# A change to a kernel

A Trainium2 kernel in raw Bass for eight cores. Each change is traced through the code before it is run; then its result is given, and at the end why.

## The inputs

The reference program's inputs, by name, type and shape, before any split over the cores:

~~~text
x: float32 [64, 64, 256]
ctx_2048: float32 [64, 64, 256]
L0_xattn_ln_w: float32 [256]
L0_xattn_ln_b: float32 [256]
L0_xattn_wq: float32 [2048, 256]
L0_xattn_wq_scale: float32 []
L0_xattn_q_in_scale: float32 [256]
L0_xattn_wqx: float32 [2048, 256]
L0_xattn_wqx_scale: float32 []
L0_xattn_qx_in_scale: float32 [256]
L0_xattn_wk: float32 [1024, 256]
L0_xattn_wk_scale: float32 []
L0_xattn_k_in_scale: float32 [256]
L0_xattn_wv: float32 [1024, 256]
L0_xattn_wv_scale: float32 []
L0_xattn_v_in_scale: float32 [256]
L0_xattn_w_kv_x: float32 [2048, 256]
L0_xattn_qln_w: float32 [128]
L0_xattn_qln_b: float32 [128]
L0_xattn_kln_w: float32 [128]
L0_xattn_kln_b: float32 [128]
L0_xattn_qxln_w: float32 [128]
L0_xattn_qxln_b: float32 [128]
L0_xattn_kxln_w: float32 [128]
L0_xattn_kxln_b: float32 [128]
L0_xattn_wproj: float32 [256, 4096]
L0_xattn_proj_w_scale: float32 []
L0_xattn_proj_in_scale: float32 []
L0_xattn_proj_smooth: float32 [4096]
L0_ffn_gate_w: float32 [8, 256]
L0_ffn_w1: float32 [8, 256, 176]
L0_ffn_w3: float32 [8, 256, 176]
L0_ffn_w2: float32 [8, 176, 256]
L0_ffn_sw1: float32 [256, 352]
L0_ffn_sw3: float32 [256, 352]
L0_ffn_sw2: float32 [352, 256]
~~~

## The kernel

This version passes the check below. Parts that the changes do not touch are left out, as marked.

~~~python
from contextlib import ExitStack
import concourse.bass as bass
from concourse import mybir
F32 = mybir.dt.float32
F16 = mybir.dt.float16
BF16 = mybir.dt.bfloat16
U16 = mybir.dt.uint16
ALU = mybir.AluOpType
ACT = mybir.ActivationFunctionType
AX = mybir.AxisListType
P = 128
H = 256
KC = H // P
NH, G = 16, 8
E, I, SI = 8, 176, 352
NE = E + SI // I
FI = NE * I
NU = -(-FI // 256)
NB = -(-FI // 512)
BLK = 512
CORES = 8
TILES = 32 // CORES
QUADS = 4 * TILES
EPS = 1e-5
FP8_MAX = 448.0
SCALE = float(P) ** -0.5
FP8_MIN_NORMAL = 2.0 ** -6
ROUND3 = 24.0
V_IN, V_LNW, V_LNB = 0, 8, 10
V_QLN, V_KLN, V_QXLN, V_KXLN = 12, 14, 16, 18
V_SMOOTH, V_WS, V_PW, V_PI = 20, 52, 56, 57
NV = 58
TQ, TK, TV, TX = range(4)
ATTN_COLS = 6144
QKV_AT = {TQ: 0, TK: 2048, TV: 3072, TX: 4096}
UP_AT = {(0, "mid"): (0,), (1, "early"): (1,), (1, "mid"): (2,), (1, "late"): (3,), (2, "early"): (4,), (2, "mid"): (5,),
         (3, "early"): (6,)}
DOWN_AT = {(1, "early"): (0,), (1, "mid"): (1,), (1, "late"): (2,), (2, "early"): (3,), (2, "mid"): (4,), (3, "early"): (5,),
           (3, "end"): (6,)}
UP_AT_DRAIN = {(0, "mid"): (0,), (0, "late"): (1,), (1, "fill"): (2,), (1, "mid"): (3,), (1, "late"): (4,), (2, "early"): (5,), (2, "late"): (6,)}
GATE_AT_DRAIN = {(0, "mid"): (0,), (1, "early"): (1,), (1, "mid"): (2,), (1, "late"): (3,), (2, "early"): (4,), (3, "early"): (5, 6)}
TANH_AT_DRAIN = {(0, "mid"): (0,), (1, "early"): (1,), (1, "mid"): (2,), (1, "late"): (3,), (2, "early"): (4,), (2, "mid"): (5,), (3, "early"): (6,)}
DOWN_AT_DRAIN = {(1, "late"): (0,), (2, "early"): (1,), (2, "late"): (2, 3), (3, "end"): (4, 5)}
UP_AT_LAST = {(0, "early"): (0, 1), (0, "mid"): (2,), (0, "late"): (3,), (1, "early"): (4,), (1, "mid"): (5,), (1, "late"): (6,)}
TANH_AT_LAST = UP_AT_LAST
GATE_AT_LAST = {(0, "early"): (0,), (0, "mid"): (1, 2), (0, "late"): (3,), (1, "early"): (4,), (1, "mid"): (5,), (1, "late"): (6,)}
DOWN_AT_LAST = {(1, "early"): (0, 1), (1, "mid"): (2,), (1, "late"): (3,), (2, "late"): (4,), (3, "end"): (5, 6)}
DEPTH = 4
def back(t, j, d):
    return t + (j - d) // 4, (j - d) % 4
def bass_xattn_moe(nc, x, cond, wqT, wkT, wvT, wqxT, wkvT, wprojT, w1T, w3T, w2, gateT, vecs, in_rows, out):
    es = ExitStack()
    with es:
        def sb(name, shape, dt=F32):
            return es.enter_context(nc.sbuf_tensor(name, shape, dt))
        def sem(name):
            return es.enter_context(nc.semaphore(name))
        w_attn = sb("w_attn", [P, KC, ATTN_COLS], F16)
        w_kv = sb("w_kv", [P, KC, 2048])
        w_proj = sb("w_proj", [P, 32, H], BF16)
        w_up = sb("w_up", [P, 2, KC, 256 * NU])
        w_down = sb("w_down", [P, 2 * NU, H])
        w_gate = sb("w_gate", [P, KC, E])
        vec = sb("vec", [P, NV])
        ident = sb("ident", [P, P])
        ident16 = sb("ident16", [P, P], BF16)
        expert_rows = sb("expert_rows", [P, 2 * NU * P], BF16)
        tri = sb("tri", [P, E, E])
        minus_half = sb("minus_half", [P, 12])
# ... lines 70 to 106 left out
        ex = sb("ex", [P, 8, 64])
        rsum = sb("rsum", [P, 8])
        rinv = sb("rinv", [P, 8])
        probs = sb("probs", [P, 4, P])
        pT = sb("pT", [P, 4, 2, P])
        cat = sb("cat", [P, 8, P], BF16)
        catm = sb("catm", [P, 8, P], BF16)
        catq = sb("catq", [P, 8, P], BF16)
        x1 = sb("x1", [P, H])
        x1keep = sb("x1keep", [P, H])
        f_stat = sb("f_stat", [P, 6])
        f_mv = sb("f_mv", [P, 2])
        f_r = sb("f_r", [P, 1])
        xn = sb("xn", [P, H])
        xnT = sb("xnT", [P, 2, KC, P])
        g_col = sb("g_col", [P, 8])
        g_sh = sb("g_sh", [P, E])
        g_ex = sb("g_ex", [P, E])
        g_sc = sb("g_sc", [P, E])
        g_gt = sb("g_gt", [P, E, E])
        g_eq = sb("g_eq", [P, E, E])
        g_rank = sb("g_rank", [P, E])
        g_sel = sb("g_sel", [P, E])
        comb = sb("comb", [P, E])
        rest = sb("rest", [P, E])
        comb3 = sb("comb3", [P, 4, 32], BF16)
        combT = sb("combT", [P, P], BF16)
        combs = sb("combs", [P, 2 * NU, P])
        th = sb("th", [P, DEPTH, 2, P])
        gu = sb("gu", [P, DEPTH, 2, P])
        act_ff = sb("act_ff", [P, DEPTH, 2, P])
        yout = sb("yout", [P, H])
        bank = [es.enter_context(nc.psum_tensor(f"bank{i}", [P, 512], F32)) for i in range(8)]
        P_BANK, T_BANK, S_BANK, V_BANK, H_BANK, Y_BANK = (0, 1), (2, 3), 4, 5, 6, 7
        s_vec, s_wd, s_wg = sem("vec_in"), sem("wdown_in"), sem("wgate_in")
        s_attn = [sem(f"wattn_in{j}") for j in range(4)]
        s_wkv = [sem(f"wkv_in{j}") for j in range(2)]
        s_wp = [sem(f"wproj_in{j}") for j in range(4)]
        s_up = sem("wup_in")
        s_rows = sem("scale_rows_in")
        const_step = sem("const_step")
        tab_step = sem("tab_step")
        pad_zeroed = sem("pad_zeroed")
        apart = sem("apart")
        x_in, c_in, r_in, out_sent = sem("x_in"), sem("cond_in"), sem("res_in"), sem("out_sent")
        z_transposed, c_transposed = sem("z_transposed"), sem("cond_transposed")
        proj_done, qk_transposed, scores_done = sem("proj_done"), sem("qk_transposed"), sem("scores_done")
        p_transposed, pv_done, o_done = sem("p_transposed"), sem("pv_done"), sem("o_done")
        xn_transposed, gate_done, comb_transposed = sem("xn_transposed"), sem("gate_done"), sem("comb_transposed")
        spread_done, up_done, down_done = sem("spread_done"), sem("up_done"), sem("down_done")
        zT_ready, condT_ready, raw_ready, v_ready = sem("zT_ready"), sem("condT_ready"), sem("raw_ready"), sem("v_ready")
        qkT_ready, exp_done, pT_ready, cat_scaled = sem("qkT_ready"), sem("exp_done"), sem("pT_ready"), sem("cat_scaled")
        xnT_ready, gexp_done, combT_ready = sem("xnT_ready"), sem("gate_exp_done"), sem("combT_ready")
        combs_ready, tanh_done = sem("combs_ready"), sem("tanh_done")
        first_in = sem("first_in")
        ln1_step, xqkv_step, xx_step = sem("ln1_step"), sem("xqkv_step"), sem("xx_step")
        stats_done, soft_step, quant_step = sem("stats_done"), sem("soft_step"), sem("quant_step")
        xhat_ready, xhat_act, xhat_pool = sem("xhat_ready"), sem("xhat_act"), sem("xhat_pool")
        o_added, ln2_step, gate_step = sem("o_added"), sem("ln2_step"), sem("gate_step")
        gated, out_ready, comb3_ready = sem("gated"), sem("out_ready"), sem("comb3_ready")
        ln1_pow, ln2_pow, rstd_step, p_ready = sem("ln1_pow"), sem("ln2_pow"), sem("rstd_step"), sem("p_ready")
        x1_kept, act_ready = sem("x1_kept"), sem("act_ready")
        def by(per, t, k):
            return max(0, min(per * t + k, per * TILES))
        def has(t, j=0):
            return 0 <= 4 * t + j < QUADS
        def ffn(t):
            return 0 <= t < TILES
        def in_drain(f):
            return f >= TILES - 2
        def last_tile(f):
            return f == TILES - 1
        def ups(f, j, place):
            if not ffn(f):
                return ()
            return (UP_AT_LAST if last_tile(f) else UP_AT_DRAIN if in_drain(f) else UP_AT).get((j, place), ())
        def gates(f, j, place):
            if not ffn(f):
                return ()
            return (GATE_AT_LAST if last_tile(f) else GATE_AT_DRAIN if in_drain(f) else UP_AT).get((j, place), ())
        def tanhs(f, j, place):
            if not ffn(f):
                return ()
            return (TANH_AT_LAST if last_tile(f) else TANH_AT_DRAIN if in_drain(f) else UP_AT).get((j, place), ())
        def earlier(u):
            return u + DEPTH * ((NU - 1 - u) // DEPTH)
        def downs(f, j, place):
            if not ffn(f):
                return ()
            return (DOWN_AT_LAST if last_tile(f) else DOWN_AT_DRAIN if in_drain(f) else DOWN_AT).get((j, place), ())
        def values_bank(t, half):
            return bank[Y_BANK if half and t < 2 else V_BANK]
        def logits(f):
            return bank[S_BANK][:, 0:E] if last_tile(f) else bank[H_BANK][:, 256:256 + E]
        def up_bank(f, u):
            banks = (V_BANK, P_BANK[1], P_BANK[0], H_BANK) if last_tile(f) else (H_BANK, *P_BANK) if in_drain(f) else (H_BANK,)
            return bank[banks[u % len(banks)]]
        def run(eng, step):
            for j in (0, 1, 2, 3):
                step(-1, j)
            for t in range(TILES + 2):
                for j in range(4):
                    step(t, j)
        def spread_to(f, q, a, b):
            where = (T_BANK[0], S_BANK, T_BANK[1], T_BANK[0]) if last_tile(f) else (T_BANK[0], Y_BANK, T_BANK[0], T_BANK[0])
            return bank[where[q]][:, P * a:P * b]
        block = es.enter_context(nc.Block())
        @block.sync
        def _(sp):
            sp.dma_start(xin[:, :], x[0:P, :]).then_inc(x_in, 16)
            sp.dma_start(scale_rows[:, :, :], in_rows.rearrange("p (a n) -> p a n", a=4)).then_inc(s_rows, 16)
            sp.dma_start(vec[:, :], vecs).then_inc(s_vec, 16)
            def load_kv(h):
                for c0 in (512 * h, 1024 + 512 * h):
                    sp.dma_start(w_kv[:, :, c0:c0 + BLK], wkvT[:, c0:c0 + BLK].rearrange("(c p) n -> p c n", p=P))\
                      .then_inc(s_wkv[h], 16)
            sp.dma_start(cin[:, :], cond[0:P, :]).then_inc(c_in, 16)
            sp.dma_start(xres[:, :], x[0:P, :]).then_inc(r_in, 16)
            def next_input(t):
                sp.wait_ge(ln1_step, by(6, t, 3))
                sp.dma_start(xin[:, :], x[bass.ts(t + 1, P), :]).then_inc(x_in, 16)
            def condition(t):
                sp.wait_ge(c_transposed, by(1, t - 1, 1))
                sp.dma_start(cin[:, :], cond[bass.ts(t, P), :]).then_inc(c_in, 16)
            def residual(t):
                sp.wait_ge(o_added, by(4, t - 1, 4))
                sp.dma_start(xres[:, :], x[bass.ts(t, P), :]).then_inc(r_in, 16)
            def tile_loads(t):
                if t < TILES:
                    condition(t)
                if t < TILES - 1:
                    next_input(t)
                if t < TILES:
                    residual(t)
                sp.wait_ge(out_ready, by(1, t - 2, 1))
                sp.dma_start(out[bass.ts(t - 2, P), :], yout[:, :]).then_inc(out_sent, 16)
            next_input(0)
            sp.wait_ge(s_attn[0], 48)
            sp.wait_ge(s_attn[1], 48)
            load_kv(0)
            load_kv(1)
            condition(1)
            sp.dma_start(w_gate[:, :, :], gateT.rearrange("(c p) n -> p c n", p=P)).then_inc(s_wg, 16)
            for w, src in enumerate((w1T, w3T)):
                sp.dma_start(w_up[:, w, :, 0:FI], src.rearrange("(c p) n -> p c n", p=P)).then_inc(s_up, 16)
            next_input(1)
            full = FI // P
            sp.dma_start(w_down[:, 0:full, :], w2[0:full * P, :].rearrange("(c p) n -> p c n", p=P)).then_inc(s_wd, 16)
            sp.dma_start(w_down[0:FI - full * P, full, :], w2[full * P:FI, :]).then_inc(s_wd, 16)
            residual(1)
            for t in range(2, TILES + 2):
                tile_loads(t)
            sp.wait_ge(out_sent, 16 * TILES)
        @block.gpsimd
        def _(pool):
            done = [0]
            def made(instruction):
                instruction.then_inc(const_step, 1)
                done[0] += 1
                pool.wait_ge(const_step, done[0])
            def load_attn(j, ty, src, c0, n):
                at = QKV_AT[ty] + c0
                pool.dma_start(w_attn[:, :, at:at + n], src[:, c0:c0 + n].rearrange("(c p) n -> p c n", p=P))\
                    .then_inc(s_attn[j], 16)
            def load_self(h):
                load_attn(h, TQ, wqT, 1024 * h, 1024)
                load_attn(h, TK, wkT, 512 * h, 512)
                load_attn(h, TV, wvT, 512 * h, 512)
            def load_proj(j):
                pool.dma_start(w_proj[:, 8 * j:8 * j + 8, :], wprojT[1024 * j:1024 * j + 1024, :]
                               .rearrange("(c p) n -> p c n", p=P)).then_inc(s_wp[j], 16)
            made(pool.memset(minus_half[:, :], -0.5))
            load_attn(0, TK, wkT, 0, 512)
            load_attn(0, TQ, wqT, 0, 1024)
            def identity(m):
                made(pool.memset(m[:, :], 0.0))
                made(pool.affine_select(out=m[:, :], in_=m[:, :], compare_op=ALU.not_equal, fill=1.0, base=0,
                                        pattern=[[-1, P]], channel_multiplier=1))
            identity(ident)
            load_attn(0, TV, wvT, 0, 512)
            def expert_band(q):
                rows = expert_rows[32 * q:32 * q + 32, :]
                made(pool.affine_select(out=rows, in_=rows, compare_op=ALU.is_ge, fill=0.0, base=0,
                                        pattern=[[1, 2 * NU * P]], channel_multiplier=-I))
                made(pool.affine_select(out=rows, in_=rows, compare_op=ALU.is_ge, fill=0.0, base=I - 1,
                                        pattern=[[-1, 2 * NU * P]], channel_multiplier=I))
            def setup_later(t, j):
                if (t, j) == (-1, 0):
                    made(pool.memset(eps_head[:, :, :], P * EPS))
                if (t, j) == (-1, 1):
                    load_self(1)
                if (t, j) == (-1, 2):
                    load_attn(2, TX, wqxT, 0, 1024)
                    load_attn(3, TX, wqxT, 1024, 1024)
                if (t, j) == (0, 0):
                    made(pool.memset(pT[:, :, :, :], 0.0))
                if (t, j) == (0, 1):
                    load_proj(0)
                    load_proj(1)
                if (t, j) == (0, 2):
                    load_proj(2)
                    load_proj(3)
                if (t, j) == (0, 3):
                    made(pool.memset(expert_rows[:, :], 1.0))
                    expert_band(0)
                if (t, j) == (1, 0):
                    pool.wait_ge(ln1_pow, by(4, t + 1, 2))
                    identity(ident16)
                    expert_band(1)
                if (t, j) == (1, 1):
                    pool.wait_ge(ln1_pow, by(4, t + 1, 4))
                    expert_band(2)
                if (t, j) == (1, 2):
                    made(pool.memset(tri[:, :, :], 1.0))
                    pool.wait_ge(p_ready, by(4, t, j))
                    made(pool.affine_select(out=tri[:, :, :], in_=tri[:, :, :], compare_op=ALU.is_ge, fill=0.0, base=-1,
                                            pattern=[[1, E], [-1, E]], channel_multiplier=0))
                    made(pool.memset(comb3[:, :, :], 0.0))
                    made(pool.memset(comb3[:, 0, E:NE], 0.5))
            def power(s, dst, src, per, t, k):
                pool.tensor_scalar(dst, src, 1.0, EPS, ALU.mult, ALU.add).then_inc(s, 1)
                pool.wait_ge(s, by(per, t, k + 1))
                pool.tensor_tensor(dst, dst, minus_half[:, 0:1], ALU.pow).then_inc(s, 1)
            def step(t, j):
                def weigh(place):
                    f = t - 2
                    for u in gates(f, j, place):
                        pool.wait_ge(gated, by(14, f, 2 * u + 2))
                        pool.wait_ge(combs_ready, by(NB, f, u // 2 + 1))
                        if u >= DEPTH:
                            pool.wait_ge(down_done, by(NU, f, u - DEPTH + 1))
                        else:
                            pool.wait_ge(down_done, by(NU, f - 1, earlier(u) + 1))
                        pool.tensor_tensor(act_ff[:, u % DEPTH, :, :], gu[:, u % DEPTH, :, :], combs[:, 2 * u:2 * u + 2, :],
                                           ALU.mult).then_inc(act_ready, 1)
                if ffn(t - 1) and j == 3:
                    pool.wait_ge(ln2_step, by(3, t - 1, 2))
                    pool.sem_inc(apart, 1)
                    power(ln2_pow, f_r[:, :], f_mv[:, 1:2], 2, t - 1, 0)
                if j > 0:
                    weigh("early")
                if has(t, j):
                    b = j % 2
                    me, mo = stats[:, b, :, 1], stats[:, b, :, 4]
                    pool.wait_ge(stats_done, by(4, t, j + 1))
                    t2, j2 = back(t, j, 2)
                    pool.wait_ge(xhat_ready, by(4, t2, j2 + 1))
                    pool.wait_ge(xhat_act, by(4, t2, j2 + 1))
                    k = 11 * j
                    pool.tensor_tensor(st_a[:, :], stats[:, b, :, 2], stats[:, b, :, 5], ALU.add).then_inc(rstd_step, 1)
                    pool.tensor_tensor(st_b[:, :], me, mo, ALU.subtract).then_inc(rstd_step, 1)
                    pool.tensor_tensor(minus_mean[:, b, :], me, mo, ALU.add).then_inc(rstd_step, 1)
                    pool.wait_ge(rstd_step, by(44, t, k + 1))
                    pool.tensor_tensor(st_a[:, :], st_a[:, :], eps_head[:, j, :], ALU.add).then_inc(rstd_step, 1)
                    pool.wait_ge(rstd_step, by(44, t, k + 2))
                    pool.tensor_tensor(st_b[:, :], st_b[:, :], st_b[:, :], ALU.mult).then_inc(rstd_step, 1)
# ... lines 363 to 391 left out
                if has(t + 1) and j == 0:
                    pool.wait_ge(ln1_step, by(6, t + 1, 2))
                    pool.sem_inc(apart, 1)
                    power(ln1_pow, ln_r[:, :], ln_mv[:, 1:2], 4, t + 1, 0)
                if has(t + 1) and j == 1:
                    pool.wait_ge(ln1_step, by(6, t + 1, 5))
                    pool.sem_inc(apart, 1)
                    power(ln1_pow, ln_r[:, :], ln_mv[:, 1:2], 4, t + 1, 2)
                if ffn(t - 1) and not last_tile(t - 1) and j == 3:
                    pool.wait_ge(o_added, by(4, t - 1, 4))
# ... lines 402 to 407 left out
        def _(act):
            act.wait_ge(const_step, 1)
            act.activation(g_ex[:, :], minus_half[:, 0:E], ACT.Exp)
            act.wait_ge(tab_step, 3)
            def step(t, j):
# ... lines 413 to 416 left out
                def evac_T(blk):
                    ln = (V_KXLN if cross1 else V_KLN) if blk == 0 else (V_QXLN if cross1 else V_QLN)
                    act.wait_ge(qk_transposed, by(12, t1, 3 * j1 + blk + 1))
                    if blk == 0:
                        act.wait_ge(scores_done, by(4, t2, j2 + 1))
                    tb = T_BANK[blk % 2]
                    act.activation(qkT[:, 4 * blk:4 * blk + 4, :].rearrange("p a b -> p (a b)"), bank[tb][:, :],
                                   ACT.Identity, scale=ln_scale[:, (ln - V_QLN) // 2:(ln - V_QLN) // 2 + 1],
                                   bias=vec[:, ln + 1:ln + 2]).then_inc(qkT_ready, 1)
                def evac_raw(blk):
                    act.wait_ge(proj_done, by(16, t, 4 * j + blk + 1))
                    act.wait_ge(qk_transposed, by(12, t2, 3 * j2 + blk + 1))
                    act.activation(raw[:, b, 4 * blk:4 * blk + 4, :].rearrange("p a b -> p (a b)"),
                                   bank[P_BANK[blk % 2]][:, :], ACT.Copy).then_inc(raw_ready, 1)
                def evac_values():
                    if not has(t, j):
                        return
                    act.wait_ge(proj_done, by(16, t, 4 * j + 4))
                    act.wait_ge(pv_done, by(8, t - 1, 2 * j + 2))
                    sc = sigma[:, TV:TV + 1] if j < 2 else 1.0
                    act.activation(vals[:, j, :], bank[P_BANK[1]][:, :], ACT.Copy, scale=sc).then_inc(v_ready, 1)
                def spread_out(q):
                    if q == 0:
                        act.wait_ge(act_ready, by(NU, t - 3, NU))
                    n = min(4, 2 * NU - 4 * q)
                    act.wait_ge(spread_done, by(NB, t - 2, q + 1))
                    act.activation(combs[:, 4 * q:4 * q + n, :].rearrange("p c n -> p (c n)"),
                                   spread_to(t - 2, q, 0, n), ACT.Copy).then_inc(combs_ready, 1)
                def scale_cat(half):
                    if not has(t2, j2):
                        return
                    act.wait_ge(pv_done, by(8, t2, 2 * j2 + half + 1))
                    t3, j3 = back(t, j, 3)
                    act.wait_ge(quant_step, by(20, t3, 5 * j3 + 5))
                    for i in range(4):
                        lc = 4 * half + i
                        last = act.activation(cat[:, lc, :], values_bank(t, half)[:, i * P:i * P + P], ACT.Copy,
                                              scale=inv_smooth[:, 8 * j2 + lc:8 * j2 + lc + 1])
                    last.then_inc(cat_scaled, 1)
                def tanh(place):
                    f = t - 2
                    for u in tanhs(f, j, place):
                        act.wait_ge(up_done, by(NU, f, u + 1))
                        if u >= DEPTH:
                            act.wait_ge(gated, by(14, f, 2 * (u - DEPTH) + 1))
                        else:
                            act.wait_ge(gated, by(14, f - 1, 2 * earlier(u) + 1))
                        act.activation(th[:, u % DEPTH, :, :].rearrange("p c n -> p (c n)"), up_bank(f, u)[:, 0:256], ACT.Tanh,
                                       scale=0.5).then_inc(tanh_done, 1)
# ... lines 466 to 480 left out
                if ffn(t - 1) and j == 3:
                    act.wait_ge(xn_transposed, by(1, t - 1, 1))
                    act.wait_ge(up_done, by(NU, t - 3, NU))
                    act.activation(xnT[:, (t - 1) % 2, :, :].rearrange("p c n -> p (c n)"), bank[T_BANK[0]][:, 0:H],
                                   ACT.Copy).then_inc(xnT_ready, 1)
# ... lines 486 to 502 left out
                    act.wait_ge(proj_done, by(16, t - 1, 16))
                    act.activation(condT[:, :, :].rearrange("p c n -> p (c n)"), bank[T_BANK[0]][:, 0:H],
                                   ACT.Copy).then_inc(condT_ready, 1)
                if j == 0:
                    scale_cat(0)
                if ffn(t - 2) and j == 0:
                    act.wait_ge(comb_transposed, by(1, t - 2, 1))
                    act.wait_ge(spread_done, by(NB, t - 3, NB))
                    act.activation(combT[:, :], bank[T_BANK[1]][:, 0:64].bitcast(BF16), ACT.Copy).then_inc(combT_ready, 1)
                if has(t1, j1):
                    act.wait_ge(soft_step, by(16, t1, 4 * j1 + 2))
                    act.wait_ge(p_ready, by(4, t2, j2 + 1))
                    act.activation(ex[:, :, :], shifted[:, :, :], ACT.Exp, scale=SCALE).then_inc(exp_done, 1)
                if j > 0:
                    evac_values()
                if j > 0:
                    scale_cat(0)
                if last_tile(t - 2) and j == 0:
                    spread_out(0)
                    spread_out(1)
                    spread_out(2)
                tanh("mid")
                if ffn(t - 2) and not last_tile(t - 2) and j == 0:
                    spread_out(0)
                if j == 0:
                    evac_values()
                if ffn(t - 1) and j == 3:
                    act.wait_ge(gate_step, by(17, t - 1, 2))
                    act.activation(g_ex[:, :], g_sh[:, :], ACT.Exp).then_inc(gexp_done, 1)
                if ffn(t - 2) and not last_tile(t - 2) and j == 1:
                    spread_out(2)
                if ffn(t - 2) and j == (1 if last_tile(t - 2) else 2):
                    spread_out(3)
                if has(t, j):
                    act.wait_ge(rstd_step, by(44, t, 11 * j + 11))
                    for h in range(4, 8):
                        last = act.activation(raw[:, b, h, :], raw[:, b, h, :], ACT.Identity, scale=rstd[:, b, h:h + 1],
                                              bias=shift[:, b, h:h + 1])
                    last.then_inc(xhat_act, 1)
                scale_cat(1)
                tanh("late")
            run(act, step)
        @block.vector
        def _(dve):
            dve.memset(w_up[:, :, :, FI:256 * NU], 0.0).then_inc(pad_zeroed, 1)
            dve.memset(w_down[96:128, 2 * NU - 1, :], 0.0).then_inc(pad_zeroed, 1)
            in_scales = vec[:, V_IN:V_IN + 8].rearrange("p (a c) -> p a c", c=KC)
            def peaks():
                dve.wait_ge(s_rows, 16)
                dve.tensor_reduce(in_peak[:, :], scale_rows[:, :, :], AX.X, ALU.max, apply_absolute_value=True).then_inc(tab_step, 1)
            def tables():
                dve.wait_ge(tab_step, 1)
                dve.tensor_scalar(in_peak[:, :], in_peak[:, :], 1e-30, None, ALU.max).then_inc(tab_step, 1)
                dve.wait_ge(s_vec, 16)
                dve.reciprocal(inv_in[:, :], vec[:, V_IN:V_IN + 8])
                dve.reciprocal(inv_smooth[:, :], vec[:, V_SMOOTH:V_SMOOTH + 32])
                dve.tensor_scalar(ln_scale[:, :], vec[:, V_QLN:V_QLN + 8:2], float(P) ** 0.5, None, ALU.mult)
                dve.tensor_tensor(out_scale[:, :], vec[:, V_PW:V_PW + 1], vec[:, V_PI:V_PI + 1], ALU.mult).then_inc(tab_step, 1)
                dve.wait_ge(tab_step, 3)
                dve.reciprocal(in_unit[:, :], in_peak[:, :])
                dve.tensor_tensor(sigma[:, :], in_peak[:, :], vec[:, V_WS:V_WS + 4], ALU.mult).then_inc(tab_step, 1)
                dve.wait_ge(tab_step, 4)
                dve.tensor_tensor(in_factor[:, :, :], in_scales, in_unit[:, :].unsqueeze(2).broadcast_to([P, 4, KC]), ALU.mult)
                dve.reciprocal(isig[:, :], sigma[:, :]).then_inc(tab_step, 1)
                dve.wait_ge(tab_step, 5)
                dve.scalar_tensor_tensor(eps_ty[:, :], isig[:, :], P * EPS, isig[:, :], ALU.mult, ALU.mult)\
                   .then_inc(tab_step, 1)
                dve.wait_ge(tab_step, 6)
                dve.wait_ge(const_step, 4)
                for h0, h1, jj, ty in ((0, 4, 0, TK), (4, 12, 0, TQ), (4, 12, 2, TX)):
                    last = dve.tensor_copy(eps_head[:, jj:jj + 2, h0:h1],
                                           eps_ty[:, ty:ty + 1].unsqueeze(2).broadcast_to([P, 2, h1 - h0]))
                last.then_inc(tab_step, 1)
            def norm_stats(s, per, t, k, src, stat, mv):
                dve.bn_stats(stat[:, :], src[:, :]).then_inc(s, 1)
                dve.wait_ge(s, by(per, t, k + 1))
                dve.sem_inc(apart, 1)
                dve.bn_aggr(mv[:, :], stat[:, :]).then_inc(s, 1)
            def split_input(s, t, tys, k=0):
                def hi():
                    dve.wait_ge(s, by(8, t, k + 6))
                    if s is xqkv_step:
                        dve.wait_ge(proj_done, by(16, t - 1, 8))
                    else:
                        dve.wait_ge(proj_done, by(16, t - 1, 16))
                    for ty in tys:
                        for c in range(KC):
                            last = dve.tensor_scalar(xp[:, ty, 0, c, :], xq[:, ty, c, :], in_factor[:, ty, c:c + 1], None,
                                                     ALU.mult)
                    last.then_inc(s, 1)
                def lo():
                    dve.wait_ge(s, by(8, t, k + 7))
                    for ty in tys:
                        for c in range(KC):
                            last = dve.scalar_tensor_tensor(xp[:, ty, 1, c, :], xq[:, ty, c, :], in_factor[:, ty, c:c + 1],
                                                            xp[:, ty, 0, c, :], ALU.mult, ALU.subtract)
                    last.then_inc(s, 1)
                return hi, lo
            def quantise(s, t, src, mask, dst, per, k, wait_dst):
                def clip():
                    dve.tensor_scalar(src, src, FP8_MAX, -FP8_MAX, ALU.min, ALU.max).then_inc(s, 1)
                def binade():
                    dve.wait_ge(s, by(per, t, k + 1))
                    dve.tensor_scalar(mask.bitcast(U16), src.bitcast(U16), 0x7F80, None, ALU.bitwise_and).then_inc(s, 1)
                def magic():
                    dve.wait_ge(s, by(per, t, k + 2))
                    dve.tensor_scalar(mask, mask, FP8_MIN_NORMAL, ROUND3, ALU.max, ALU.mult).then_inc(s, 1)
                def push():
                    dve.wait_ge(s, by(per, t, k + 3))
                    dve.tensor_tensor(src, src, mask, ALU.add).then_inc(s, 1)
                def pull():
                    dve.wait_ge(s, by(per, t, k + 4))
                    wait_dst()
                    dve.tensor_tensor(dst, src, mask, ALU.subtract).then_inc(s, 1)
                return clip, binade, magic, push, pull
            def step(t, j):
# ... lines 619 to 623 left out
                def nothing():
                    return None
# ... lines 626 to 632 left out
                def head_stats(blk):
                    if not has(t, j):
                        return
                    dve.wait_ge(raw_ready, by(12, t, 3 * j + blk + 1))
                    if blk == 0:
                        dve.wait_ge(rstd_step, by(44, t2, 11 * j2 + 11))
                    for h in range(4 * blk, 4 * blk + 4):
                        last = dve.bn_stats(stats[:, b, h, :], raw[:, b, h, :])
                    if blk == 2:
                        last.then_inc(stats_done, 1)
                def normalise():
                    if not has(t, j):
                        return
                    dve.wait_ge(rstd_step, by(44, t, 11 * j + 9))
                    for h in range(4):
                        last = dve.tensor_scalar(raw[:, b, h, :], raw[:, b, h, :], minus_mean[:, b, h:h + 1], rstd[:, b, h:h + 1],
                                                 ALU.add, ALU.mult)
                    last.then_inc(xhat_ready, 1)
                def finish(f):
                    dve.wait_ge(down_done, by(NU, f, NU))
                    if not last_tile(f):
                        dve.wait_ge(x1_kept, by(1, f, 1))
                    dve.wait_ge(out_sent, by(16, f - 1, 16))
                    dve.tensor_tensor(yout[:, :], bank[Y_BANK][:, 0:H], (x1 if last_tile(f) else x1keep)[:, :], ALU.add)\
                       .then_inc(out_ready, 1)
# ... lines 658 to 663 left out
                def gate_unit(place):
                    fu = t - 2
                    for u in gates(fu, j, place):
                        dve.wait_ge(tanh_done, by(NU, fu, u + 1))
                        if u >= DEPTH:
                            dve.wait_ge(act_ready, by(NU, fu, u - DEPTH + 1))
                        else:
                            dve.wait_ge(act_ready, by(NU, fu - 1, earlier(u) + 1))
                        gated_u = gu[:, u % DEPTH, :, :].rearrange(flat)
                        dve.scalar_tensor_tensor(gated_u, th[:, u % DEPTH, :, :].rearrange(flat), 1.0, up_bank(fu, u)[:, 0:256],
                                                 ALU.add, ALU.mult).then_inc(gated, 1)
                        dve.wait_ge(gated, by(14, fu, 2 * u + 1))
                        dve.tensor_tensor(gated_u, gated_u, up_bank(fu, u)[:, 256:512], ALU.mult).then_inc(gated, 1)
                def scaled_input(ty):
                    for c in range(KC):
                        last = dve.tensor_scalar(xs[:, ty, c, :], zT[:, c, :], inv_in[:, 2 * ty + c:2 * ty + c + 1], None, ALU.mult)
                    return last
                xclip = xbinade = xmagic = xpush = xpull = xhi = xlo = nothing
                def first_inputs():
                    for i, ty in enumerate((TK, TQ, TV)):
                        scaled_input(ty).then_inc(first_in, 1)
                        dve.wait_ge(first_in, 8 * i + 1)
                        for part in quantise(first_in, 0, xs[:, ty].rearrange(flat), xm[:, ty].rearrange(flat),
                                             xq[:, ty].rearrange(flat), 8, 8 * i + 1, nothing):
                            part()
                        for part in split_input(first_in, 0, (ty,), 8 * i):
                            part()
                    dve.wait_ge(first_in, 24)
                    dve.sem_inc(xqkv_step, 8)
                if has(t) and has(t + 1) and j == 2:
                    whole = "p a b c -> p (a b c)"
                    xclip, xbinade, xmagic, xpush, xpull = quantise(
                        xqkv_step, t + 1, xs[:, 0:3].rearrange(whole), xm[:, 0:3].rearrange(whole),
                        xq[:, 0:3].rearrange(whole), 8, 1, nothing)
                if has(t) and j == 0:
                    xclip, xbinade, xmagic, xpush, xpull = quantise(
                        xx_step, t, xs[:, 3].rearrange(flat), xm[:, 3].rearrange(flat),
                        xq[:, 3].rearrange(flat), 8, 1, nothing)
                    xhi, xlo = split_input(xx_step, t, (TX,))
                yhi = ylo = nothing
                if has(t) and has(t + 1) and j == 3:
                    yhi, ylo = split_input(xqkv_step, t + 1, (TQ, TK, TV))
                due = ffn(t - 2) and j == 0
                def rank_greater():
                    if due:
                        dve.wait_ge(gate_step, by(17, t - 2, 5))
                        dve.tensor_tensor(g_gt[:, :, :], sc_f, sc_e, ALU.is_gt).then_inc(gate_step, 1)
                def rank_equal():
                    if due:
                        dve.tensor_tensor(g_eq[:, :, :], sc_f, sc_e, ALU.is_equal).then_inc(gate_step, 1)
                def rank_before():
                    if due:
                        dve.wait_ge(const_step, 18)
                        dve.wait_ge(gate_step, by(17, t - 2, 7))
                        dve.tensor_tensor(g_eq[:, :, :], g_eq[:, :, :], tri[:, :, :], ALU.mult).then_inc(gate_step, 1)
                def rank_ahead():
                    if due:
                        dve.wait_ge(gate_step, by(17, t - 2, 8))
                        dve.tensor_tensor(g_gt[:, :, :], g_gt[:, :, :], g_eq[:, :, :], ALU.add).then_inc(gate_step, 1)
                def rank_sum():
                    if due:
                        dve.wait_ge(gate_step, by(17, t - 2, 9))
                        dve.tensor_reduce(g_rank[:, :], g_gt[:, :, :], AX.X, ALU.add).then_inc(gate_step, 1)
                def select():
                    if due:
                        dve.wait_ge(gate_step, by(17, t - 2, 10))
                        dve.scalar_tensor_tensor(g_sel[:, :], g_rank[:, :], 1.5, g_sc[:, :], ALU.is_lt,
                                                 ALU.mult).then_inc(gate_step, 1)
                def select_sum():
                    if due:
                        dve.wait_ge(gate_step, by(17, t - 2, 11))
                        dve.tensor_reduce(g_col[:, 3:4], g_sel[:, :], AX.X, ALU.add).then_inc(gate_step, 1)
                def select_inverse():
                    if due:
                        dve.wait_ge(gate_step, by(17, t - 2, 12))
                        dve.reciprocal(g_col[:, 4:5], g_col[:, 3:4]).then_inc(gate_step, 1)
                def weights():
                    if due:
                        dve.wait_ge(gate_step, by(17, t - 2, 13))
                        dve.tensor_scalar(comb[:, :], g_sel[:, :], g_col[:, 4:5], 0.5, ALU.mult, ALU.mult).then_inc(gate_step, 1)
                def weights_high():
                    if due:
                        dve.wait_ge(gate_step, by(17, t - 2, 14))
                        dve.wait_ge(comb_transposed, by(1, t - 3, 1))
                        dve.tensor_copy(comb3[:, 0, 0:E], comb[:, :]).then_inc(gate_step, 1)
                def weights_rest():
                    if due:
                        dve.wait_ge(gate_step, by(17, t - 2, 15))
                        dve.tensor_tensor(rest[:, :], comb[:, :], comb3[:, 0, 0:E], ALU.subtract).then_inc(gate_step, 1)
                def weights_middle():
                    if due:
                        dve.wait_ge(gate_step, by(17, t - 2, 16))
                        dve.tensor_copy(comb3[:, 1, 0:E], rest[:, :]).then_inc(gate_step, 1)
                def weights_low():
                    if due:
                        dve.wait_ge(gate_step, by(17, t - 2, 17))
                        dve.tensor_tensor(comb3[:, 2, 0:E], rest[:, :], comb3[:, 1, 0:E], ALU.subtract).then_inc(comb3_ready, 1)
# ... lines 761 to 785 left out
                if has(t + 1) and j == 1:
                    dve.wait_ge(ln1_pow, by(4, t + 1, 2))
                    dve.tensor_scalar(yln[:, :], xin[:, :], ln_mv[:, 0:1], ln_r[:, :], ALU.subtract, ALU.mult).then_inc(ln1_step, 1)
                if has(t + 1) and j == 2:
                    dve.wait_ge(ln1_pow, by(4, t + 1, 4))
                    dve.wait_ge(z_transposed, by(1, t, 1))
                    dve.tensor_scalar(zln[:, :], yln[:, :], ln_mv[:, 0:1], ln_r[:, :], ALU.subtract, ALU.mult).then_inc(ln1_step, 1)
# ... lines 793 to 818 left out
                if has(t + 1) and j == 0:
                    dve.wait_ge(x_in, by(16, t + 1, 16))
                    dve.wait_ge(ln1_pow, by(4, t, 3))
                    dve.wait_ge(ln1_step, by(6, t, 6))
                    norm_stats(ln1_step, 6, t + 1, 0, xin, ln_stat, ln_mv)
# ... lines 824 to 898 left out
        def _(pe):
            pe.wait_ge(const_step, 3)
            def transposes(dst, src, n):
                for i in range(n):
                    last = nc.tensor.transpose(bank[dst][:, i * P:i * P + P], src(i), ident[:, :])
                return last
            def step(t, j):
# ... lines 906 to 936 left out
                def project(blk):
                    if blk == 0:
                        pe.wait_ge(raw_ready, by(12, t1, 3 * j1 + 3))
                        if j == 0 and t == 0:
                            pe.wait_ge(first_in, 8)
                        elif j == 0:
                            pe.wait_ge(xqkv_step, by(8, t, 8))
                        if j == 2:
                            pe.wait_ge(condT_ready, by(1, t, 1))
                        if t == 0 and cross:
                            pe.wait_ge(s_wkv[j - 2], 32)
                        elif t == 0:
                            pe.wait_ge(s_attn[j], 48)
                    elif blk == 1:
                        if (t, j) == (0, 0):
                            pe.wait_ge(first_in, 16)
                        if j == 2:
                            pe.wait_ge(xx_step, by(8, t, 8))
                        if t == 0 and cross:
                            pe.wait_ge(s_attn[j], 16)
                        pe.wait_ge(v_ready, by(4, t1, j1 + 1))
                    else:
                        pe.wait_ge(raw_ready, by(12, t, 3 * j + blk - 1))
                    if (t, j, blk) == (0, 0, 3):
                        pe.wait_ge(first_in, 24)
                    dst = bank[P_BANK[blk % 2]][:, :]
                    if cross and blk in (0, 3):
                        c0 = (1024 if blk == 3 else 0) + 512 * (j % 2)
                        for c in range(KC):
                            last = nc.tensor.matmul(dst, condT[:, c, :], w_kv[:, c, c0:c0 + BLK],
                                                    start=(c == 0), stop=(c == KC - 1))
                    else:
                        h = j % 2
                        ty, c0 = {0: (TK, 512 * h), 3: (TV, 512 * h)}.get(blk, (TX if cross else TQ, 1024 * h + 512 * (blk - 1)))
                        at = QKV_AT[ty] + c0
                        for c in range(KC):
                            for part in range(2):
                                last = nc.tensor.matmul(dst, xp[:, ty, part, c, :], w_attn[:, c, at:at + BLK],
                                                        start=(c == 0 and part == 0), stop=(c == KC - 1 and part == 1))
                    last.then_inc(proj_done, 1)
# ... lines 977 to 1013 left out
                def down(fu, u):
                    pe.wait_ge(act_ready, by(NU, fu, u + 1))
                    if u == 0 and last_tile(fu):
                        pe.wait_ge(out_ready, by(1, fu - 1, 1))
                    elif u == 0:
                        pe.wait_ge(combs_ready, by(NB, fu, 2))
                    for ch in range(2):
                        last = nc.tensor.matmul(bank[Y_BANK][:, 0:H], act_ff[:, u % DEPTH, ch, :], w_down[:, 2 * u + ch, :],
                                                start=(u == 0 and ch == 0), stop=(u == NU - 1 and ch == 1))
                    last.then_inc(down_done, 1)
                def spread(q):
                    if q == 0:
                        pe.wait_ge(combT_ready, by(1, t - 2, 1))
                        pe.wait_ge(qkT_ready, by(12, t1, 3 * j1 + 3))
                        pe.wait_ge(xnT_ready, by(1, t - 2, 1))
                        if has(t):
                            pe.wait_ge(condT_ready, by(1, t, 1))
                    elif q == 1 and t == 2:
                        pe.wait_ge(cat_scaled, by(8, 1, 4))
                    elif q == 1 and not last_tile(t - 2):
                        pe.wait_ge(out_ready, by(1, t - 3, 1))
                    elif q == 2 and not last_tile(t - 2):
                        pe.wait_ge(combs_ready, by(NB, t - 2, 1))
                        pe.wait_ge(qkT_ready, by(12, t1, 3 * j1 + 3))
                    elif q == 3:
                        pe.wait_ge(combs_ready, by(NB, t - 2, 1 if last_tile(t - 2) else 3))
                        pe.wait_ge(qkT_ready, by(12, t1, 3 * j1 + 3))
                        if has(t + 1):
                            pe.wait_ge(zT_ready, by(1, t + 1, 1))
                    for i in range(4 * q, min(4 * q + 4, 2 * NU)):
                        last = nc.tensor.matmul(spread_to(t - 2, q, i % 4, i % 4 + 1),
                                                expert_rows[:, P * i:P * i + P], combT[:, :], start=True, stop=True)
                    last.then_inc(spread_done, 1)
                def feed(place):
                    for u in ups(t - 2, j, place):
                        up(u)
                    for u in downs(t - 2, j, place):
                        down(t - 2, u)
                if (t, j) == (2, 1):
                    pe.wait_ge(s_wd, 32)
                if (t, j) == (1, 3):
                    pe.wait_ge(s_wg, 16)
                if (t, j) == (2, 0):
                    pe.wait_ge(s_up, 32)
                    pe.wait_ge(const_step, 18)
                    pe.wait_ge(pad_zeroed, 2)
                if has(t, j):
                    project(0)
                if has(t1, j1):
                    transpose_qk(0)
                if has(t, j):
                    project(1)
                if has(t1, j1):
                    transpose_qk(1)
                if has(t, j):
                    project(2)
                if has(t1, j1):
                    transpose_qk(2)
                feed("early")
                if ffn(t - 1) and j == 3:
                    pe.wait_ge(ln2_step, by(3, t - 1, 3))
                    pe.wait_ge(combs_ready, by(NB, t - 2, NB))
                    pe.wait_ge(qkT_ready, by(12, t1, 3 * j1 + 3))
                    transposes(T_BANK[0], lambda i: xn[:, i * P:i * P + P], 2).then_inc(xn_transposed, 1)
                if has(t2, j2):
                    pe.wait_ge(p_ready, by(4, t2, j2 + 1))
                    pe.wait_ge(qkT_ready, by(12, t1, 3 * j1 + 2))
                    transposes(T_BANK[1], lambda i: probs[:, i, :], 4).then_inc(p_transposed, 1)
                if has(t1, j1):
                    pe.wait_ge(qkT_ready, by(12, t1, 3 * j1 + 3))
                    t4, j4 = back(t, j, 4)
                    pe.wait_ge(o_added, by(4, t4, j4 + 1))
                    for g in range(4):
                        for bt in range(2):
                            last = nc.tensor.matmul(bank[S_BANK][:, P * g + 64 * bt:P * g + 64 * bt + 64],
                                                    qkT[:, 4 + 2 * g + bt, :],
                                                    qkT[:, g, 64 * bt:64 * bt + 64], start=True, stop=True)
                    last.then_inc(scores_done, 1)
                if has(t + 1) and j == 2:
                    pe.wait_ge(ln1_step, by(6, t + 1, 6))
                    pe.wait_ge(qkT_ready, by(12, t1, 3 * j1 + 3))
                    transposes(T_BANK[0], lambda i: zln[:, i * P:i * P + P], 2).then_inc(z_transposed, 1)
                if has(t, j):
                    project(3)
                if has(t) and j == 0:
                    pe.wait_ge(c_in, by(16, t, 16))
                    pe.wait_ge(qkT_ready, by(12, t1, 3 * j1 + 3))
                    transposes(T_BANK[0], lambda i: cin[:, i * P:i * P + P], 2).then_inc(c_transposed, 1)
                feed("fill")
                if has(t2, j2):
                    values(0)
# ... lines 1105 to 1133 left out
                if ffn(t - 2) and j == 0:
                    spread(0)
                    spread(1)
                    if last_tile(t - 2):
                        spread(2)
                        down(t - 3, NU - 1)
                if ffn(t - 2) and j == (1 if last_tile(t - 2) else 2):
                    spread(3)
# ... lines 1142 to 1145 left out
def kernel(**a):
# ... lines 1147 to 1152 left out
    def turned(w):
        return np.ascontiguousarray(w.T)
    def inner(w, s):
        return np.ascontiguousarray(np.concatenate([np.transpose(w, (1, 0, 2)).reshape(H, E * I), s], axis=1))
    def column(v):
        return v.reshape(-1, P).T
    def spread(v):
        return np.broadcast_to(v.reshape(1, 1), (P, 1))
# ... lines 1161 to 1173 left out
    def token_share(v, core):
        return v.reshape(-1, H)[core * TILES * P:(core + 1) * TILES * P]
    per_core = [{"x": token_share(a["x"], core), "cond": token_share(a["ctx_2048"], core), **shared} for core in range(CORES)]
    nc = bacc.Bacc("TRN2", target_bir_lowering=False, num_devices=1)
    args = [nc.dram_tensor(f"in_{n}", v.shape, mybir.dt.from_np(v.dtype), kind="ExternalInput").ap()
            for n, v in per_core[0].items()]
    out = nc.dram_tensor("out", (TILES * P, H), F32, kind="ExternalOutput").ap()
# ... lines 1181 to 1185 left out
~~~

## The check

Each version is built for the chip and then run in the instruction-level simulator with its race detector on. The run must end, and the outputs must be finite and agree with the reference within bounds. A version can fail by a data race, a semaphore race, a deadlock, NaN or inf, wrong values, a read of memory that it has not written, or a refusal by the build. The simulator fills memory that was never written with NaN and refuses most reads of bytes that still belong to an earlier tile. The race detector takes semaphore waits and drains, with what follows from them, as order. Queue order serves between TensorE's matmuls and transposes, except in the row-tile case below; on another engine it does not order a compute instruction's write after an earlier compute instruction's read, whatever the distance. It also counts as data races, when nothing orders them, two engines on one PSUM bank and 32-partition quadrant, reads included; two matmuls from different row tiles of one tiling mode into one bank and quadrant; and two Pool instructions in which different Q7 cores both read or both write the same 16 partitions, the cores being counted from each operand's start partition. A wait on an engine's compute instruction covers its earlier compute instructions. Most reads of SBUF or PSUM bytes last written under another tensor's name are refused, padding included.

## Change 1, to the kernel above

~~~diff
--- before.py
+++ after.py
@@ -148,6 +148,7 @@
         tab_step = sem("tab_step")
         pad_zeroed = sem("pad_zeroed")
         apart = sem("apart")
+        band_made, bands_copied = sem("band_made"), sem("bands_copied")
         x_in, c_in, r_in, out_sent = sem("x_in"), sem("cond_in"), sem("res_in"), sem("out_sent")
         z_transposed, c_transposed = sem("z_transposed"), sem("cond_transposed")
         proj_done, qk_transposed, scores_done = sem("proj_done"), sem("qk_transposed"), sem("scores_done")
@@ -254,6 +255,9 @@
             sp.dma_start(w_down[:, 0:full, :], w2[0:full * P, :].rearrange("(c p) n -> p c n", p=P)).then_inc(s_wd, 16)
             sp.dma_start(w_down[0:FI - full * P, full, :], w2[full * P:FI, :]).then_inc(s_wd, 16)
             residual(1)
+            sp.wait_ge(band_made, 1)
+            for q in range(1, 4):
+                sp.dma_start(expert_rows[32 * q:32 * q + 32, :], expert_rows[0:32, :]).then_inc(bands_copied, 16)
             for t in range(2, TILES + 2):
                 tile_loads(t)
             sp.wait_ge(out_sent, 16 * TILES)
@@ -284,12 +288,13 @@
                                         pattern=[[-1, P]], channel_multiplier=1))
             identity(ident)
             load_attn(0, TV, wvT, 0, 512)
-            def expert_band(q):
-                rows = expert_rows[32 * q:32 * q + 32, :]
+            def expert_band():
+                rows = expert_rows[0:32, :]
+                pool.wait_ge(pad_zeroed, 3)
                 made(pool.affine_select(out=rows, in_=rows, compare_op=ALU.is_ge, fill=0.0, base=0,
                                         pattern=[[1, 2 * NU * P]], channel_multiplier=-I))
-                made(pool.affine_select(out=rows, in_=rows, compare_op=ALU.is_ge, fill=0.0, base=I - 1,
-                                        pattern=[[-1, 2 * NU * P]], channel_multiplier=I))
+                pool.affine_select(out=rows, in_=rows, compare_op=ALU.is_ge, fill=0.0, base=I - 1,
+                                   pattern=[[-1, 2 * NU * P]], channel_multiplier=I).then_inc(band_made, 1)
             def setup_later(t, j):
                 if (t, j) == (-1, 0):
                     made(pool.memset(eps_head[:, :, :], P * EPS))
@@ -306,16 +311,11 @@
                 if (t, j) == (0, 2):
                     load_proj(2)
                     load_proj(3)
-                if (t, j) == (0, 3):
-                    made(pool.memset(expert_rows[:, :], 1.0))
-                    expert_band(0)
+                if (t, j) == (0, 0):
+                    expert_band()
                 if (t, j) == (1, 0):
                     pool.wait_ge(ln1_pow, by(4, t + 1, 2))
                     identity(ident16)
-                    expert_band(1)
-                if (t, j) == (1, 1):
-                    pool.wait_ge(ln1_pow, by(4, t + 1, 4))
-                    expert_band(2)
                 if (t, j) == (1, 2):
                     made(pool.memset(tri[:, :, :], 1.0))
                     pool.wait_ge(p_ready, by(4, t, j))
@@ -544,6 +544,7 @@
             run(act, step)
         @block.vector
         def _(dve):
+            dve.memset(expert_rows[0:32, :], 1.0).then_inc(pad_zeroed, 1)
             dve.memset(w_up[:, :, :, FI:256 * NU], 0.0).then_inc(pad_zeroed, 1)
             dve.memset(w_down[96:128, 2 * NU - 1, :], 0.0).then_inc(pad_zeroed, 1)
             in_scales = vec[:, V_IN:V_IN + 8].rearrange("p (a c) -> p a c", c=KC)
@@ -713,7 +714,7 @@
                         dve.tensor_tensor(g_eq[:, :, :], sc_f, sc_e, ALU.is_equal).then_inc(gate_step, 1)
                 def rank_before():
                     if due:
-                        dve.wait_ge(const_step, 18)
+                        dve.wait_ge(const_step, 13)
                         dve.wait_ge(gate_step, by(17, t - 2, 7))
                         dve.tensor_tensor(g_eq[:, :, :], g_eq[:, :, :], tri[:, :, :], ALU.mult).then_inc(gate_step, 1)
                 def rank_ahead():
@@ -1055,8 +1056,9 @@
                     pe.wait_ge(s_wg, 16)
                 if (t, j) == (2, 0):
                     pe.wait_ge(s_up, 32)
-                    pe.wait_ge(const_step, 18)
-                    pe.wait_ge(pad_zeroed, 2)
+                    pe.wait_ge(const_step, 13)
+                    pe.wait_ge(pad_zeroed, 3)
+                    pe.wait_ge(bands_copied, 48)
                 if has(t, j):
                     project(0)
                 if has(t1, j1):
~~~

### Trace

1. The diff, hunk by hunk.
 - Semaphores `band_made` and `bands_copied` are added.
 - SP, after `residual(1)`: a wait on `band_made` 1, then three DMAs from `expert_rows[0:32]` to rows 32–63, 64–95 and 96–127, each adding 16 to `bands_copied`.
 - Pool `expert_band`: only rows 0–31, a wait on `pad_zeroed` 3, the first select inside `made`, the second incrementing `band_made`.
 - Pool `setup_later`: the memset of `expert_rows` and the calls for bands 0, 1 and 2 go, with one wait on `ln1_pow` at (1, 1). `expert_band()` now runs at (0, 0).
 - DVE: a memset of `expert_rows[0:32]` to 1.0, adding 1 to `pad_zeroed`.
 - DVE `rank_before`: `const_step` 18 becomes 13.
 - PE at (2, 0): `const_step` 18 becomes 13, `pad_zeroed` 2 becomes 3, and `bands_copied` 48 is added.

2. Sizes. NE = 8 + 352 // 176 = 10, FI = 1760, NU = 7, so `expert_rows` has 2 * 7 * 128 = 1792 columns of BF16. No tensor is added, so SBUF and PSUM use is unchanged.

3. New DVE memset. The output is SBUF, BF16, 32 partitions from partition 0, which is legal for VectorE. Does anything touch those rows before it? The old Pool memset is gone, and the first Pool select reads them after `pool.wait_ge(pad_zeroed, 3)`. DVE makes exactly three increments of `pad_zeroed`: this memset and the two pads. A value of 3 needs all three, so the 1.0 values have landed. DVE issues them at its start with no wait in front, so Pool cannot be held there for long.

4. The two selects. Both read and write rows 0–31 in place. The first is `made(...)`, and `made` ends in `pool.wait_ge(const_step, done[0])`, so the second starts after the first has completed. The Trainium skill warns that consecutive Pool instructions are no barrier between Q7 cores; this wait provides the order here. The second select carries no following Pool wait, but the printed later Pool instructions do not touch `expert_rows`.

5. The copies. SP waits on `band_made` 1, an increment attached to the second select, so it fires on completion. The sources are rows 0–31 and the destinations are disjoint from them and from each other. The DMAs share a source, which is only read. Partition steps come from dim 0, and each row is contiguous, 3584 bytes. Three increments of 16 give 48, and PE waits for 48, the full sum, so no partial count can meet it. Every byte of rows 32–127 is written under the same name before the spread matmuls read it.

6. Values in rows 96–127. Before the change they held 1.0 from the full memset; now they hold the band. The matching rows of `combT` come from `comb3[:, 3, :]`, which the Pool memset sets to 0.0 and no printed line writes otherwise. The product is 0 either way, and the values are finite. Rows 32–63 and 64–95 formerly received the same band as row group 0, since each `affine_select` counts partitions from its operand's start. The copies give the same numbers.

7. Can SP block the flow? `residual(1)` waits on `o_added` 4, from tile 0. `band_made` comes at Pool (0, 0), which needs no SP transfer placed after the new wait. The wait opens.

8. The removed `ln1_pow` wait at (1, 1) only guarded `expert_band(2)` in position; `identity(ident16)` keeps its own at (1, 0). Nothing in the printed lines relied on the former.

9. The `const_step` count. Before the change, the calls of `made` were: `minus_half` 1; `identity(ident)` 2, 3; `eps_head` 4; `pT` 5; `expert_rows` memset 6; band 0 at 7, 8; `identity(ident16)` 9, 10; band 1 at 11, 12; band 2 at 13, 14; `tri` memset 15; `tri` select 16; `comb3` memsets 17, 18. The total is 18, which agrees exactly with both old waits. The earlier constants agree too: ACT waits for 1, PE for 3, DVE for 4.

10. The same count after the change: `minus_half` 1; `identity(ident)` 2, 3; `eps_head` 4; `pT` 5, because its branch at (0, 0) stands first; first select of the band 6; the second select goes to `band_made` and adds nothing; `identity(ident16)` 7, 8; `tri` memset 9; `tri` select 10; `comb3` memset 11; the 0.5 memset 12. The total is 12. By subtraction: 18 − 1 (memset) − 4 (bands 1 and 2) − 1 (second select of band 0) = 12. The value 13 forgets the last of these.

11. Could another increment reach 13? `made` waits for exactly `done[0]`, a count kept by Pool alone; an increment from another engine would weaken those waits. `setup_later` is printed whole. Lines 363 to 391 of the Pool step are left out; nothing printed points to a `made` there. One executed before (1, 2) would leave the old wait at 18 short of `comb3`, and one after it would exceed the old constants. The exact match of step 9 speaks against both.

12. Consequence. PE reaches (2, 0) and executes `pe.wait_ge(const_step, 13)` before `project(0)`; the semaphore stays at 12. With TILES = 4, tiles 2 and 3 still need PE. DVE reaches `rank_before` at (2, 0), where `due` is true, and waits for 13 as well. Pool, ACT and SP then run until they need `proj_done`, `down_done` or `out_ready`, which never advance. SP cannot finish its loop, because `out_ready` for tile 0 needs the FFN. No schedule supplies a thirteenth increment.

13. Ranking. The memset, selects, copies and their semaphores are ordered, and the values are equal. The riskiest new access, the DMA read of rows 0–31, is closed by `sp.wait_ge(band_made, 1)`. The one fault is the constant 13 against a total of 12, certain on every schedule by the printed lines. The forecast is that PE and DVE stall at tile step (2, 0) and the run does not end.

Verdict before the run: it deadlocks (chance of passing: 4 in 100).

### Result

The version deadlocked.

~~~text
DeadlockException: Deadlock detected!
simulate(): machine quiescent with 5 timeline(s) still parked — deadlock:
  Core 0: PE is stuck at I-3613 (EventSemaphore, just before kernel.py:975): const_step (Sem115) is 12 and must be >= 13. Everything found on this core that adds to it has run; PL I-379 (Memset, kernel.py:325) is the last in program order.
  Core 0: DVE is stuck at I-2262 (EventSemaphore, just before kernel.py:719): const_step (Sem115) is 12 and must be >= 13. Everything found on this core that adds to it has run; PL I-379 (Memset, kernel.py:325) is the last in program order.
  Core 0: PL is stuck at I-422 (EventSemaphore, just before kernel.py:356): stats_done (Sem156) is 8 and must be >= 9. DVE I-2289 (BNStats, kernel.py:641) would add 1, but comes 19 instructions after I-2262, where DVE is stuck; 7 more instructions would add to it.
  Core 0: ACT is stuck at I-1143 (EventSemaphore, just before kernel.py:429): proj_done (Sem127) is 32 and must be >= 33. PE I-3618 (Matmult, kernel.py:975) would add 1, but comes 5 instructions after I-3613, where PE is stuck; 31 more instructions would add to it.
  Core 0: SP is stuck at I-85 (DMACopy, kernel.py:234): o_added (Sem162) is 5 and must be >= 8. DVE I-2359 (TensorScalarPtr, kernel.py:889) would add 1, but comes 61 instructions after I-2262, where DVE is stuck; 10 more instructions would add to it.
~~~

## Trying a fix

Steps 10 and 12 found this fault: the message leaves `const_step` at 12 while PE and DVE each ask for 13, at (2, 0) and in `rank_before`. Pool, ACT and SP are parked behind them. Both constants must be 12; an extra increment would only pad the count.

~~~diff
--- before.py
+++ after.py
@@ -715,5 +715,5 @@
                 def rank_before():
                     if due:
-                        dve.wait_ge(const_step, 13)
+                        dve.wait_ge(const_step, 12)
                         dve.wait_ge(gate_step, by(17, t - 2, 7))
                         dve.tensor_tensor(g_eq[:, :, :], g_eq[:, :, :], tri[:, :, :], ALU.mult).then_inc(gate_step, 1)
@@ -1057,5 +1057,5 @@
                 if (t, j) == (2, 0):
                     pe.wait_ge(s_up, 32)
-                    pe.wait_ge(const_step, 13)
+                    pe.wait_ge(const_step, 12)
                     pe.wait_ge(pad_zeroed, 3)
                     pe.wait_ge(bands_copied, 48)
~~~

The twelfth increment belongs to the 0.5 memset of `comb3`, so a wait for 12 opens and still covers `tri`, `ident16` and `comb3`. The second band select is covered through `band_made` and `bands_copied` 48. The remaining risk is a fault hidden behind the stall, in the copied bands or in a left-out line that relied on the removed `ln1_pow` wait. Nothing printed shows one, so the run should pass. Chance of passing: 93 in 100.

The patched version passed the check.

The run confirms that 12 opens both waits and that no hidden fault stood behind them; the patched version was not run on a chip. The patch cures the fault: it moves two constants to the true count, adds no order and gives up no part of the change. No printed wait on `const_step` still asks for more than 12. The two lines were tested together, neither alone.

## Why change 1 failed

A wait for at least a count opens only if the remaining increments reach it, and moving `.then_inc` to `band_made` takes one from `const_step`. The rule comes from the code's count and the message. Before the change both waits asked for exactly the number of `made` calls, so they opened and covered the last constant. A chip would hang too (not run): the Trainium skill's page on debugging hangs names unsatisfiable semaphore waits as a cause.

The trace in hindsight. Step 10 decided it, with step 9's exact 18.

Step 11's inference fails where it uses "one after it would exceed the old constants" as an argument against a hidden call. A nineteenth increment after `comb3` would still meet `>= 18`, and would have supplied the thirteenth here. That part rested on left-out Pool lines, and the message settles it: every adder has run at 12. The patched version's pass agrees with that count.

Step 12 is false in "Pool, ACT and SP then run until they need `proj_done`, `down_done` or `out_ready`". Only ACT stops on one of these. Pool stops on `stats_done` 9, and SP in `residual(2)` on `o_added` at 5 of 8, before its `out_ready` wait.

To carry over. When a change removes counted setup instructions or moves one's increment to another semaphore, recount every remaining increment and compare the count with each wait on the old semaphore, left-out lines included as a doubt. A wait above the total never opens, and a wait at or below it must still reach the increment of the last instruction that it guards.
